# A change to a kernel

A Trainium2 kernel in raw Bass. Each change is traced through the code before it is run; then its result is given, and at the end why.

## The inputs

From the reference program:

~~~python
kernel_name = 'mk_decoder_postln_d1_seqx_r4_9ef18f'
~~~

The reference program's inputs, by name, type and shape:

~~~text
x: float32 [16, 128, 256]
ctx_1024: float32 [16, 128, 256]
L0_attn_wq_lin: float32 [256, 256]
L0_attn_bq_lin: float32 [256]
L0_attn_wk_lin: float32 [256, 256]
L0_attn_bk_lin: float32 [256]
L0_attn_wv_lin: float32 [256, 256]
L0_attn_bv_lin: float32 [256]
L0_attn_wq_loc: float32 [256, 256]
L0_attn_bq_loc: float32 [256]
L0_attn_wk_loc: float32 [256, 256]
L0_attn_bk_loc: float32 [256]
L0_attn_wv_loc: float32 [256, 256]
L0_attn_bv_loc: float32 [256]
L0_attn_wo: float32 [256, 256]
L0_attn_bo: float32 [256]
L0_attn_wg1: float32 [768, 256]
L0_attn_bg1: float32 [256]
L0_attn_wg2: float32 [256, 256]
L0_attn_bg2: float32 [256]
L0_attn_rel_bias: float32 [129, 16]
L0_attn_ln_g: float32 [256]
L0_attn_ln_b: float32 [256]
L0_xattn_Wq: float32 [256, 256]
L0_xattn_Wk: float32 [256, 256]
L0_xattn_Wv: float32 [256, 256]
L0_xattn_Wo: float32 [256, 256]
L0_ffn_router_weight: float32 [32, 256]
L0_ffn_router_bias: float32 [32]
L0_ffn_gate_w: float32 [32, 128, 256]
L0_ffn_up_w: float32 [32, 128, 256]
L0_ffn_down_w: float32 [32, 256, 128]
L0_ffn_shared_gate_w: float32 [256, 256]
L0_ffn_shared_up_w: float32 [256, 256]
L0_ffn_shared_down_w: float32 [256, 256]
~~~

## The kernel

This version passes the check below. Parts that the changes do not touch are left out, as marked.

~~~python
from contextlib import ExitStack
import concourse.bass as bass
import numpy as np
from concourse import mybir
F32 = mybir.dt.float32
F16 = mybir.dt.float16
BF16 = mybir.dt.bfloat16
ALU = mybir.AluOpType
ACT = mybir.ActivationFunctionType
AX_X = mybir.AxisListType.X
U32 = mybir.dt.uint32
P = 128
D = 256
KT = D // P
NB = 16
# ... lines 16 to 25 left out
EI = 128
EW = 6 * EI
PIECES = ((0, 1, 2), (3, 4))
NCH = NB // 2
FIRST_SH = 17
# ... lines 31 to 43 left out
NEG = -1e30
# ... lines 45 to 51 left out
C_SG, C_SU, C_SD = 1024, 1280, 1536
# ... lines 53 to 55 left out
FRONT_WORDS = 28 * D + 4 * VROW
# ... lines 57 to 63 left out
W_PIECES = [(0, c * WCHUNK, WCHUNK) for c in (*FIRST_PIECES, *range(NPROJ, W1COLS // WCHUNK))] + [(1, c, 228) for c in range(0, W2COLS, 228)]
# ... lines 65 to 68 left out
def wait(eng, sem, value):
    if not isinstance(value, int) or value > 0:
        eng.wait_ge(sem, value)
def live(n, count=NB):
# ... lines 73 to 75 left out
def unrolled(lag, step, count=NB):
    for i in range(count + lag):
        step(i, i % 2, i // 2)
class Turns:
    def __init__(self, orders, lags, reads, emptied, counts={}, every={}):
        self.orders, self.lags, self.reads, self.emptied, self.counts, self.every = orders, lags, reads, emptied, counts, every
    def wait(self, pe, use, n):
        i = n + self.lags[use]
        for order in self.orders:
            k = order.index(use) if use in order else 0
            while use in order and i + k // len(order) >= 0:
                k -= 1
                prev = order[k % len(order)]
                tile = i + k // len(order) - self.lags[prev]
                each = self.every.get(prev, 1)
                if 0 <= tile < self.counts.get(prev, NB) and (tile + 1) % each == 0:
                    pe.wait_ge(self.emptied[prev], self.reads.get(prev, 1) * (tile + 1) // each)
                    break
def decoder_kernel(nc, x, ctx_t, wcat, vecs, rowvecs, rel_bias, consts, masks, experts, rbias_d, out):
    es = ExitStack()
    with es:
        def sb(name, shape, dt=F32, st=es):
            return st.enter_context(nc.sbuf_tensor(name, shape, dt))
        stage_sems = []
        def sem(name):
            stage_sems.append(nc.alloc_semaphore(name=name))
            return stage_sems[-1]
        banks = [es.enter_context(nc.psum_tensor(f"bank{i}", [P, 512], F32)) for i in range(8)]
# ... lines 104 to 118 left out
        front = sb("front", [P, FRONT_WORDS], F16)
# ... lines 120 to 142 left out
        front_filled = {u: sem(f"xps_{u}") for u in ("XT", "XPQ", "XPK", "XPV")}
        front_emptied = {u: sem(f"xrd_{u}") for u in ("XT", "XPQ", "XPK", "XPV")}
# ... lines 145 to 158 left out
        with ExitStack() as st:
# ... lines 160 to 221 left out
            LAGS = {"PJ3": 3, "P0": 4, "PJ4": 2, "P1": 4, "KV0": 4, "KV1": 4, "PJ1": 3, "TT": 5, "WO": 7, "S0": 3, "S1": 3, "S2": 3,
                    "S3": 3, "Z2": 6, "P2": 4, "PJ2": 2, "PJ5": 2, "T": 0, "P3": 4, "Z1": 5, "NUM": 4}
            ORDERS = [["PJ4", "S3"],
# ... lines 225 to 255 left out
            with nc.Block() as block:
                @block.sync
                def _(sp):
                    def piece(c):
                        t, col, width = W_PIECES[c]
# ... lines 261 to 290 left out
                def _(pool):
# ... lines 292 to 304 left out
                    def low_part(c):
                        t, col, width = W_PIECES[c]
# ... lines 307 to 426 left out
                def _(act):
                    def high_part(c):
                        t, col, width = W_PIECES[c]
                        act.wait_ge(w_in[c % WB], 16 * (c // WB + 1))
                        act.activation(w_parts[0][t][:, :, col:col + width], wst[:, c % WB, :, 0:width], ACT.Copy).then_inc(w_hi_done, 1)
                    for c in range(3):
                        t, col, width = W_PIECES[c]
# ... lines 434 to 482 left out
                    def exps(n, g):
                        if live(n):
                            act.wait_ge(sc_part[g], (GH - 1) * (n + 1))
                            act.wait_ge(sc_rd[g], n + 1)
                            for j in range(GH):
                                done = act.activation(sc[:, g, j], sc[:, g, j], ACT.Exp, bias=mn[:, n % 2, g, j:j + 1], scale=-1.0)
# ... lines 489 to 602 left out
                def _(dve):
                    def low_part(c):
                        t, col, width = W_PIECES[c]
# ... lines 606 to 674 left out
                    def maxes(n, g):
                        if live(n):
# ... lines 677 to 680 left out
                            for j in range(GH):
                                dve.tensor_tensor_reduce(
                                    out=sc[:, g, j], in0=sc_bank[g][:, j * P:(j + 1) * P], in1=rel[:, g, j],
                                    scale=-1.0, scalar=-NEG, op0=ALU.add, op1=ALU.min, accum_out=mn[:, n % 2, g, j:j + 1]
# ... lines 685 to 743 left out
                            dve.scalar_tensor_tensor(xk_lo[:, n, :, b], front_room["XPK"][:, 0:D].rearrange("p (k t) -> p k t", k=KT), par[:, b:b + 1],
                                                     xk_hi[:, n, :, b], ALU.mult, ALU.subtract).then_inc(front_emptied["XPK"], 1)
# ... lines 746 to 786 left out
                def _(pe):
# ... lines 788 to 790 left out
                    def scores(n):
                        if live(n):
# ... lines 793 to 797 left out
                            for m in range(KT):
                                for t, (qq, kk) in enumerate(((q_hi, k_hi), (q_hi, k_lo), (q_lo, k_hi))):
                                    for j in range(NG):
                                        r = slice(32 * j, 32 * j + 32)
                                        done = pe.matmul(sc_bank[j][:, m * 2 * P:(m + 1) * 2 * P], qq[r, s, m],
# ... lines 803 to 887 left out
                    def gate1(n):
                        if live(n):
# ... lines 890 to 894 left out
                            for m in range(KT):
                                t = 0
                                for w, hp in ((w_hi, 0), (w_lo, 0), (w_hi, 1)):
                                    for k in range(6):
                                        part = (lwT_hi, lwT_lo)[hp][:, s, k] if k < 4 else hT[:, n, hp, k - 4]
                                        col = C_WG1 + (k // 2) * D + m * P
# ... lines 901 to 947 left out
                    W, C = (w2_hi, w2_lo), (c_hi, c_lo)
# ... lines 949 to 1007 left out
        c.sem, c.banks, c.x_rows, c.y_rows = sem, banks, x_rows, y_rows
        c.xs, c.xT, c.w_hi, c.w_lo = xs, hT, w2_hi, w2_lo
# ... lines 1010 to 1015 left out
        c.front_filled, c.front_emptied, c.front = front_filled, front_emptied, front
# ... lines 1017 to 1019 left out
        c.count = sb("count", [P, NE])
        c.pad_block, c.padded = pad_block, padded
        c.scattered = [sem(f"scattered{k}") for k in range(RR)]
        c.fill_row, c.fill_r, c.filled = sb("fill_row", [P, NE], U32), sem("fill_r"), [sem(f"filled{k}") for k in range(PAD_GROUPS)]
# ... lines 1024 to 1026 left out
def chain(eng, sem, per, n):
    done = [0]
    def link(instruction):
        done[0] += 1
        instruction.then_inc(sem, 1)
        eng.wait_ge(sem, per * n + done[0])
        assert done[0] <= per
# ... lines 1034 to 1036 left out
def cross_attention(nc, c, ctx_t, experts, consts, rbias_d, out):
    sem, banks, xs, w_hi, w_lo, ident, par, neghalf = c.sem, c.banks, c.xs, c.w_hi, c.w_lo, c.ident, c.par, c.neghalf
# ... lines 1039 to 1041 left out
    x1, x1T, cst, c_hi, c_lo = c.x1, c.x1T, c.cst, c.c_hi, c.c_lo
    xq_hi, xq_lo, xk_hi, xk_lo, xv, xv_heads = c.xq_hi, c.xq_lo, c.xk_hi, c.xk_lo, c.xv, c.xv_heads
    shared = c
# ... lines 1045 to 1053 stand in the diff
        xmv = s2("xmv", [P, 2, 2])
        xvar = s2("xvar", [P, 2, 1])
        xrstd = s2("xrstd", [P, 2, 1])
        xshift = s2("xshift", [P, 2, 1])
# ... lines 1058 to 1081 stand in the diff
            return room[u][:, 0:D].rearrange("p (k t) -> p k t", k=KT)
        def of_heads(u):
            return room[u][:, 0:D].rearrange("p (h d) -> p h d", h=NH)
# ... lines 1085 to 1127 left out
        with ExitStack() as until_tiles:
            def s2u(name, shape, dt=F32):
                return until_tiles.enter_context(nc.sbuf_tensor(name, shape, dt))
# ... lines 1131 to 1135 left out
        layer = expert_layer(nc, c, st, consts, out)
# ... lines 1137 to 1143 left out
        def pad_rows(eng, kind, first, end):
            eng.wait_ge(shared.fill_r, 1)
            eng.wait_ge(shared.padded, 32)
            _, rows = nc.values_load_multi_w_load_instructions(
                shared.fill_row[0:1, first:end], engines=[kind], min_val=0, max_val=NE * CAP - P,
                skip_runtime_bounds_check_because="an expert's rows start at a multiple of CAP and are at most CAP - P")
            for e, v in enumerate(rows, first):
                eng.dma_start(shared.x_rows[bass.ds(v, P), :].rearrange("(a b) w -> a (b w)", a=PAD_PARTS),
                              shared.pad_block.rearrange("(a b) w -> a (b w)", a=PAD_PARTS)).then_inc(shared.filled[e * PAD_GROUPS // NE], 16)
        with nc.Block() as block:
            @block.sync
            def _(sp):
# ... lines 1156 to 1163 left out
                def spread_rows(n):
                    if live(n):
                        q = n % RR
                        sp.wait_ge(xhl_lo, n + 1)
                        wait(sp, shared.scattered[q], 16 * TOPK * (n // RR))
                        sp.dma_start(rows4[:, q, :, 0:D], xhl[:, n % 4].bitcast(U32).rearrange("p s d -> p (s d)").unsqueeze(1).to_broadcast([P, TOPK, D])
                                     ).then_inc(spread[q], 16)
                for i in range(NB + 7):
                    context(i + 1)
                    spread_rows(i - 7)
# ... lines 1174 to 1180 stand in the diff
                for t, v in ((gsum[:, :, NGRP:], PAD), (grep[:], PAD), (cand[:, :, NE:], PAD), (crep[:], PAD)):
                    pool.memset(t, v).then_inc(ones_set, 1)
                def c_low(n):
                    if FRONT <= n < NB:
                        pool.wait_ge(chi_r, n + 1)
                        wait(pool, filled["XPK"], n - 1)
                        wait(pool, filled["XPV"], n - 1)
                        pool.tensor_tensor(c_lo[:, n % 2], cst[:, n % 2], c_hi[:, n % 2], ALU.subtract).then_inc(clo_r, 1)
                def we_low(n):
                    if live(n):
                        k = 0
                        for j, piece in enumerate(PIECES[k]):
                            pool.wait_ge(we_hi_done[k], len(PIECES[k]) * n + j + 1)
                            pool.tensor_tensor(pair(shared.we_lo, piece, n), arrived(piece), pair(shared.we_hi, piece, n), ALU.subtract
                                               ).then_inc(we_lo_done[k], 1)
                def pow_(n):
                    if live(n):
# ... lines 1198 to 1200 left out
                        pool.tensor_scalar(xvar[:, s], xmv[:, s, 1:2], LN_EPS, None, ALU.add).then_inc(xln_var, 1)
# ... lines 1202 to 1204 left out
                        pool.tensor_scalar(xshift[:, s], xmv[:, s, 0:1], xrstd[:, s], -1.0, ALU.mult, ALU.mult).then_inc(xln_shift, 1)
                def xhl_low(n):
                    if live(n):
                        pool.wait_ge(xhl_hi, n + 1)
                        pool.tensor_tensor(xhl[:, n % 4, 1], xs[:, n], xhl[:, n % 4, 0], ALU.subtract).then_inc(xhl_lo, 1)
# ... lines 1210 to 1233 left out
            def _(act):
# ... lines 1235 to 1266 left out
                def minT_(n):
                    if live(n):
# ... lines 1269 to 1271 left out
                        act.activation(minT[:], room["MT"][:].bitcast(BF16)[:, 0:P], ACT.Copy).then_inc(emptied["MT"], 1)
                def exps(n, g):
                    if live(n):
                        act.wait_ge(xscT_ps[g], n + 1)
                        wait(act, xpv_ps, 4 * n - 2 + 2 * (g // 2))
                        act.activation(pT[:, g], scT_bank[g][:].rearrange("p (h q) -> p h q", h=GH), ACT.Exp, scale=-1.0).then_inc(xp_r[g], 1)
                def oT_(n):
                    if live(n):
                        act.wait_ge(xpv_ps, 4 * (n + 1))
                        wait(act, xo_ps, n)
                        act.activation(oT[:], room["OT"][:], ACT.Copy).then_inc(emptied["OT"], 1)
                def aT_high(n):
                    if live(n):
                        act.wait_ge(filled["XT2"], n + 1)
                        wait(act, filled["XWO"], n - 1)
                        act.activation(aT[:, n % 2, 0], features("XT2"), ACT.Copy).then_inc(aThi_r, 1)
                def x2(n):
                    if live(n):
                        s = n % 2
                        act.wait_ge(xln_shift, n + 1)
                        act.activation(xs[:, n], room["XWO"][:, 0:D], ACT.Identity, scale=xrstd[:, s], bias=xshift[:, s]).then_inc(x2_ready, 1)
                def xhl_high(n):
                    if live(n):
                        act.wait_ge(x2_ready, n + 1)
                        wait(act, filled["TX"], n - 3)
                        wait(act, spread[(n - 4) % RR], 16 * ((n - 4) // RR + 1))
                        act.activation(xhl[:, n % 4, 0], xs[:, n], ACT.Copy).then_inc(xhl_hi, 1)
                def x2T_(n):
                    if live(n):
                        act.wait_ge(filled["TX"], n + 1)
                        act.activation(shared.xT[:, n], flipped("TX"), ACT.Copy).then_inc(emptied["TX"], 1)
                def logits_exp(n):
                    if live(n):
# ... lines 1305 to 1332 stand in the diff
                    exps(i - 3, 0)
                    exps(i - 3, 1)
                    exps(i - 3, 2)
# ... lines 1336 to 1343 stand in the diff
                dve.wait_ge(rc_in, 64)
                dve.wait_ge(ones_set, 4)
                dve.tensor_copy(shared.count[:], shared.first[:]).then_inc(count_set, 1)
# ... lines 1347 to 1352 left out
                def min_parts(n):
                    if live(n):
# ... lines 1355 to 1359 left out
                        dve.tensor_tensor(min_hl[:, :, GH:2 * GH], mnx[:, n % 2], min_hl[:, :, 0:GH], ALU.subtract).then_inc(min_lo_r, 1)
                def xk_low(n):
                    if FRONT <= n < NB:
                        wait(dve, xscT_ps[NG - 1], n - 1)
                        dve.wait_ge(xkhi_r, 2 * (n + 1))
                        for b in range(2):
                            dve.scalar_tensor_tensor(xk_lo[:, n % 2, :, b], features("XPK"), par[:, b:b + 1], xk_hi[:, n % 2, :, b],
                                                     ALU.mult, ALU.subtract).then_inc(emptied["XPK"], 1)
                def xq_low(n):
                    if FRONT <= n < NB:
                        dve.wait_ge(xqhi_r, n + 1)
                        dve.scalar_tensor_tensor(xq_lo[:, n % 2], features("XPQ"), -QK_SCALE, xq_hi[:, n % 2], ALU.mult, ALU.subtract
                                                 ).then_inc(emptied["XPQ"], 1)
                def x1T_low(n):
                    if FRONT_X <= n < NB:
                        dve.wait_ge(x1hi_r, n + 1)
                        dve.tensor_tensor(x1T[:, n % 2, 1], features("XT"), x1T[:, n % 2, 0], ALU.subtract).then_inc(emptied["XT"], 1)
# ... lines 1377 to 1379 left out
                        dve.tensor_tensor(aT[:, n % 2, 1], features("XT2"), aT[:, n % 2, 0], ALU.subtract).then_inc(emptied["XT2"], 1)
# ... lines 1381 to 1398 left out
                def st(n):
                    if live(n):
                        s = n % 2
                        dve.wait_ge(filled["XWO"], n + 1)
                        wait(dve, xln_mv, n - 1)
                        dve.bn_stats(xstats[:, s], room["XWO"][:, 0:D]).then_inc(xln_stat, 1)
                        dve.wait_ge(xln_stat, n + 1)
                        wait(dve, x2_ready, n - 1)
                        dve.bn_aggr(xmv[:, s], xstats[:, s]).then_inc(xln_mv, 1)
# ... lines 1408 to 1452 left out
                def weights(n):
                    if pair_done(n):
                        link = chain(dve, weight_step, WEIGHT_STEPS, n // 2)
                        dve.wait_ge(mask_step, MASK_STEPS * (n // 2 + 1))
                        link(dve.scalar_tensor_tensor(wraw[:], cout[:, :, 0:NE], TAKEN, score[:], ALU.is_equal, ALU.mult))
                        link(dve.tensor_reduce(wsum[:], wraw[:], AX_X, ALU.add))
                        link(dve.tensor_scalar(wsum[:], wsum[:], 1e-20, None, ALU.add))
                        link(dve.reciprocal(winv[:], wsum[:]))
                        link(dve.scalar_tensor_tensor(wt[:], wraw[:], ROUTE_SCALE, winv[:].unsqueeze(2).to_broadcast([P, 2, NE]), ALU.mult, ALU.mult))
                def places(n):
                    if pair_done(n):
                        link = chain(dve, place_step, PLACE_STEPS, n // 2)
                        dve.wait_ge(filled["CN"], n // 2 + 1)
                        link(dve.tensor_tensor(slots[:], room["CN"][:, 0:2 * NE].rearrange("p (s e) -> p s e", s=2),
                                               shared.count[:].unsqueeze(1).to_broadcast([P, 2, NE]), ALU.add))
                        dve.tensor_tensor(shared.count[:], room["CN"][:, 2 * NE:3 * NE], shared.count[:], ALU.add).then_inc(emptied["CN"], 1)
                        link(dve.tensor_tensor(ykey[:], slots[:], selc[:], ALU.mult))
                        dve.wait_ge(emptied["CN"], n // 2 + 1)
                def slots_(n):
                    if pair_done(n):
# ... lines 1473 to 1476 left out
                        dve.tensor_scalar(slot_ix[:, n - 1:n + 1], y8[:, :, 0:TOPK], -1.0, None, ALU.add).then_inc(slot_step, 1)
                        for b in (n - 1, n):
                            wait(dve, shared.scattered[b % RR], 16 * TOPK * (b // RR))
                            dve.tensor_copy(rows4[:, b % RR, :, D:D + 1], dest_f[:, b].unsqueeze(2)).then_inc(slot_step, 1)
                def payload(n):
                    if pair_done(n):
# ... lines 1483 to 1485 left out
                        dve.wait_ge(pay_step, start + 1)
                        dve.tensor_tensor(wpick[:], wpick[:], wt[:].unsqueeze(2).to_broadcast([P, 2, TOPK, NE]), ALU.mult).then_inc(pay_step, 1)
# ... lines 1488 to 1510 stand in the diff
                    mins(i - 3, 3)
                    rsx_(i - 5)
                    min_parts(i - 3)
                    ao_(i - 5)
# ... lines 1515 to 1525 stand in the diff
                    groups(i - 6)
# ... lines 1527 to 1533 stand in the diff
                        layer.count_tiles(dve)
                    if i == NB + 8:
                        layer.add_up_tiles(dve)
                    if i == NB + 9:
                        layer.tables(dve)
                layer.on_vector(dve)
            @block.tensor
            def _(pe):
                pe.wait_ge(shared.front_set, 4)
                pe.wait_ge(rc_in, 64)
                pe.wait_ge(shared.id16_r, 1)
                pe.wait_ge(shared.idb_r, 3 + GH)
                W = (w_hi, w_lo)
                C = (c_hi, c_lo)
                def products(u, lhs, rhs, tiles, width, first=True):
                    for m in range(tiles):
                        t = 0
                        for x_, y_ in ((0, 0), (0, 1), (1, 0)):
                            for k in range(KT):
                                last = pe.matmul(room[u][:, m * width:(m + 1) * width], lhs(x_, k, m), rhs(y_, k, m),
                                                 start=first and t == 0, stop=t == 5)
                                t += 1
                    last.then_inc(filled[u], 1)
                def flip(u, source):
                    for part in range(2):
                        for k in range(KT):
                            last = pe.transpose(flipped(u)[:, part, k], source[:, part, k * P:(k + 1) * P], shared.ident16[:])
                    last.then_inc(filled[u], 1)
                def x1_T(n):
                    if FRONT_X <= n < NB:
                        wait_turn(pe, "XT", n)
# ... lines 1565 to 1583 left out
                def scores(n, groups):
                    if live(n):
# ... lines 1586 to 1590 left out
                        for m in range(KT):
                            for t, (qq, kk) in enumerate(PRODUCTS):
                                for j in groups:
                                    r = slice(32 * j, 32 * j + 32)
                                    done = pe.matmul(sc_bank[j][:, m * 2 * P:(m + 1) * 2 * P], qq[r, s, m],
                                                     kk[r, s, m].rearrange("p b t -> p (b t)"), start=t == 0, stop=t == 2)
                                    if m == KT - 1 and t == 2:
                                        done.then_inc(xsc_ps[j], 1)
# ... lines 1599 to 1603 left out
                def scores_T(n, groups):
                    if live(n):
# ... lines 1606 to 1609 left out
                        for m in range(KT):
                            for b in range(2):
                                at = slice((2 * m + b) * P, (2 * m + b + 1) * P)
                                for t, (qq, kk) in enumerate(PRODUCTS):
# ... lines 1614 to 1616 left out
                                for j in groups:
                                    r = slice(32 * j, 32 * j + 32)
                                    done = pe.matmul(scT_bank[j][:, at], pick_min[r, 2 * m + b], minT[r], start=False, stop=True)
                                    if m == KT - 1 and b == 1:
                                        done.then_inc(xscT_ps[j], 1)
                def weighted(n, g, m):
                    if live(n):
                        if m == 0:
                            pe.wait_ge(xp_r[g], n + 1)
                            pe.wait_ge(xp_r[g + 1], n + 1)
# ... lines 1627 to 1632 stand in the diff
                            last = pe.matmul(room["OT"][VW * k:VW * (k + 1), r * P:(r + 1) * P],
                                             xv[:, n % 2, (4 * r + k) * (HD + 1):(4 * r + k) * (HD + 1) + VW], pT[:, j, 2 * m + b],
                                             start=True, stop=True)
                        last.then_inc(xpv_ps, 1)
                def heads_back(n):
                    if live(n):
                        pe.wait_ge(emptied["OT"], n + 1)
                        wait(pe, xpv_rd, n)
                        for r in range(4):
                            last = pe.transpose(o_bank[:, r * P:(r + 1) * P], oT[:, r * P:(r + 1) * P], ident[:])
                        last.then_inc(xo_ps, 1)
# ... lines 1644 to 1649 stand in the diff
                        last.then_inc(filled["XT2"], 1)
                def out_proj(n):
                    if live(n):
                        wait_turn(pe, "XWO", n)
                        pe.wait_ge(emptied["XT2"], n + 1)
                        pe.matmul(room["XWO"][:, 0:D], ident[:], xs[:, n], start=True, stop=False)
                        products("XWO", lambda s, k, m: aT[:, n % 2, s, k], lambda s, k, m: W[s][:, k, C_XO:C_XO + D], 1, D, first=False)
                def x2_T(n):
                    if live(n):
                        wait_turn(pe, "TX", n)
                        pe.wait_ge(xhl_lo, n + 1)
                        flip("TX", xhl[:, n % 4])
                def logits(n):
                    if live(n):
                        wait_turn(pe, "LG", n)
                        pe.wait_ge(emptied["TX"], n + 1)
                        t = 0
                        for x_, y_ in ((0, 0), (0, 1), (1, 0)):
                            for k in range(KT):
                                last = pe.matmul(room["LG"][:, 0:NE], shared.xT[:, n, x_, k], W[y_][:, k, C_RT:C_RT + NE], start=t == 0, stop=t == 5)
                                t += 1
                        last.then_inc(filled["LG"], 1)
                def counts(n):
                    if pair_done(n):
                        wait_turn(pe, "CN", n)
                        pe.wait_ge(mask_step, MASK_STEPS * (n // 2 + 1))
                        CN = room["CN"]
                        for at, parts in ((0, ((shared.tri16, 0),)), (NE, ((shared.tri16, 1), (shared.ones16, 0))), (2 * NE, ((shared.ones16, 0), (shared.ones16, 1)))):
# ... lines 1678 to 1701 stand in the diff
                    k_proj(i - 2)
                    weighted(i - 4, 0, 0)
# ... lines 1704 to 1712 left out
                    counts(i - 7)
                    scores_T(i - 3, (0, 1))
# ... lines 1715 to 1725 stand in the diff
                    pe.wait_ge(we_lo_done[k], len(PIECES[k]) * NB)
                layer.on_tensor(pe, lambda bank: bank is room["SD"] and pe.wait_ge(emptied["SD"], NCH))
def expert_layer(nc, c, st, consts, out):
    sem, banks, xs, W, ident, neghalf = c.sem, c.banks, c.xs, (c.w_hi, c.w_lo), c.ident, c.neghalf
    E = (c.we_hi, c.we_lo)
    U = 6
# ... lines 1732 to 1740 left out
    def s3(name, shape, dt=F32):
        return st.enter_context(nc.sbuf_tensor(name, shape, dt))
# ... lines 1743 to 1750 left out
    after = s3("after", [P, NE])
# ... lines 1752 to 1758 left out
    with ExitStack() as before_tail:
        def s3t(name, shape, dt=F32):
            return before_tail.enter_context(nc.sbuf_tensor(name, shape, dt))
# ... lines 1762 to 1790 left out
    GT_BANK = [b[:].bitcast(F16)[:, 0:2 * D].rearrange("p (s k t) -> p s k t", s=2, k=KT) for b in banks[5:8]]
    TR_BANK = [b[:, D:D + P] for b in banks[5:8]]
    GU_BANK, DN_BANK = banks[0:3], banks[3:5]
# ... lines 1794 to 1796 left out
    ix_r = sem("ix_r")
# ... lines 1798 to 1804 left out
    def on_sync(sp, read_up_to, pad_rows):
        for q in range(RR):
            sp.wait_ge(c.scattered[q], 16 * TOPK * len(range(q, NB, RR)))
        sp.wait_ge(c.padded, 32)
        rows = [e * CAP for e in range(NE)]
        for n in range(NT):
            if n in LATE_PADS:
                pad_rows(*LATE_PADS[n])
            if n < NE and n % (NE // PAD_GROUPS) == 0:
                sp.wait_ge(c.filled[n * PAD_GROUPS // NE], 16 * NE // PAD_GROUPS)
            if n == NE:
                sp.wait_ge(tab_ready, 2)
            if n >= NE and n % REGS == 0:
                _, rows = nc.values_load_multi_w_load_instructions(
                    tile_row[0:1, n - NE:n - NE + REGS], engines=[mybir.EngineType.SP], min_val=0, max_val=NE * CAP,
                    skip_runtime_bounds_check_because="the table's rows are at most NE * CAP")
            if n < G:
                read_up_to((4 * RW * (n + 1) - 1) // (2 * 2 * KT * P))
            if by_expert(n - G):
                sp.wait_ge(yo_r, n - G + 1)
            elif by_table(n - G):
                sp.wait_ge(eh_r, n - G + 1)
                sp.wait_ge(ix_r, n - G + 1)
            sp.dma_start(xg[:, n % G], c.x_rows[bass.ds(rows[n % REGS] if n >= NE else rows[n], P), :]).then_inc(gathered[n % G], 16)
        for q in range(YO):
            sp.wait_ge(stored[q], 16 * len(range(q, NT, YO)))
        for n in range(NB):
            wait(sp, ya_r, n - YS + 1)
            wait(sp, yb_r, n - YS + 1)
            sp.dma_start(yg[:, n % YS], c.y_rows[n * P * TOPK:(n + 1) * P * TOPK, :].rearrange("(p k) d -> p (k d)", k=TOPK)
                         ).then_inc(y_in[n % YS], 16)
        for p in range(4):
# ... lines 1837 to 1844 stand in the diff
            n = i
            if live(n):
                pool.wait_ge(y_in[n % YS], 16 * (n // YS + 1))
                wait(pool, ysum_ps, n - 1)
                pool.tensor_tensor(ya[:, n % 2], yg[:, n % YS, 0:D], yg[:, n % YS, D:2 * D], ALU.add).then_inc(ya_r, 1)
# ... lines 1850 to 1855 left out
    def on_scalar(act):
        def tile(i, s, h):
            n = i - L_GT
            if live(n, NT):
# ... lines 1860 to 1863 left out
                act.activation(gT[:, n % U], GT_BANK[n % len(GT_BANK)], ACT.Copy).then_inc(gt_r, 1)
            for n in due(i, L_HI):
                wait(act, dn_ps, n - U + 1)
                if by_expert(n):
                    act.wait_ge(eh_r, n + 1)
                    act.activation(eh_hi[:, n % U], eh[:, n % U], ACT.Copy).then_inc(ehhi_r, 1)
                else:
                    act.wait_ge(tr_ps, n - NE + 1)
                    act.wait_ge(gt_ps, min(n + L_TR + 1, NT))
                    act.activation(eh_hi[:, n % U], TR_BANK[(n + L_TR) % len(TR_BANK)], ACT.Copy).then_inc(ehhi_r, 1)
# ... lines 1874 to 1917 left out
    def on_vector(dve):
# ... lines 1919 to 1952 left out
        def final(i, p, h):
# ... lines 1954 to 1959 left out
            if live(n):
# ... lines 1961 to 1969 left out
                dve.tensor_scalar(fvar[:, q], fmv[:, n % 4, 1:2], LN_EPS, None, ALU.add).then_inc(f_var, 1)
            n = i - 2
            if live(n):
                dve.wait_ge(f_rstd, n + 1)
                wait(dve, fin_r, n - 3)
                dve.tensor_scalar(fshift[:, n % 4], fmv[:, n % 4, 0:1], frstd[:, n % 4], -1.0, ALU.mult, ALU.mult).then_inc(fshift_r, 1)
        unrolled(2, final)
    def on_tensor(pe, shared_done):
        def products(o, lhs, rhs, tiles, width):
            for m in range(tiles):
                t = 0
                for x_, y_ in ((0, 0), (0, 1), (1, 0)):
                    for k in range(KT):
                        done = pe.matmul(o[:, m * width:(m + 1) * width], lhs(x_, k, m), rhs(y_, k, m),
                                         start=t == 0, stop=t == 5)
                        t += 1
            return done
        owners = [e * EI for e in range(NE)]
        def tile(i, s, h):
# ... lines 1989 to 1992 left out
            if live(n, NT):
                if n == NE:
                    pe.wait_ge(tab_ready, 2)
                if n >= NE and n % REGS == 0:
                    _, values = nc.values_load_multi_w_load_instructions(
                        tile_e[0:1, n - NE:n - NE + REGS], engines=[mybir.EngineType.PE], min_val=0, max_val=(NE - 1) * EI,
                        skip_runtime_bounds_check_because="the table's values are at most (NE - 1) * EI")
# ... lines 2000 to 2005 stand in the diff
                             ).then_inc(gu_ps, 1)
                else:
                    t = 0
                    for x_, y_ in ((0, 0), (1, 0), (0, 1)):
                        for k in range(KT):
                            done = pe.matmul(GU_BANK[n % len(GU_BANK)][:, 0:2 * EI].rearrange("p (m w) -> p m w", m=2), gT[:, n % U, x_, k],
                                             E[y_][k][:, :, bass.ds(e, EI)], start=t == 0, stop=t == 5)
                            t += 1
                    done.then_inc(gu_ps, 1)
            wait(pe, gt_r, min(i - len(GT_BANK) + 1, NT))
# ... lines 2016 to 2019 left out
                pe.wait_ge(eh_r, n + 1)
                pe.transpose(TR_BANK[i % len(TR_BANK)], eh[:, n % U], ident[:]).then_inc(tr_ps, 1)
# ... lines 2022 to 2029 stand in the diff
                                            c.ident16[:])
                done.then_inc(gt_ps, 1)
            for n in due(i, L_DN):
                e = owners[n]
                H = (eh_hi, eh_lo)
# ... lines 2035 to 2038 left out
                for t, (x_, y_) in enumerate(((0, 0), (1, 0), (0, 1))):
                    done = pe.matmul(DN_BANK[n % 2][:, 0:D].rearrange("p (h w) -> p h w", h=2), H[x_][:, n % U], E[y_][KT][:, :, bass.ds(e, EI)],
                                     start=t == 0, stop=t == 2)
                done.then_inc(dn_ps, 1)
# ... lines 2043 to 2050 left out
    layer = Shared()
    layer.on_sync, layer.on_gpsimd, layer.on_scalar, layer.on_vector, layer.on_tensor = on_sync, on_gpsimd, on_scalar, on_vector, on_tensor
    layer.count_tiles, layer.add_up_tiles, layer.tables = count_tiles, add_up_tiles, tables
    return layer
# ... lines 2055 to 2095 left out
~~~

## The check

Each version is built for the chip and then run in the instruction-level simulator with its race detector on. The run must end, and the outputs must be finite and agree with the reference within bounds. A version can fail by a data race, a semaphore race, a deadlock, NaN or inf, wrong values, a read of memory that it has not written, or a refusal by the build. The simulator fills memory that was never written with NaN and refuses most reads of bytes that still belong to an earlier tile.

## Change 1, to the kernel above

~~~diff
--- before.py
+++ after.py
@@ -1045,9 +1045,9 @@
     with ExitStack() as st:
         def s2(name, shape, dt=F32):
             return st.enter_context(nc.sbuf_tensor(name, shape, dt))
-        shid = c.front[:, 0:4 * D].bitcast(F32).rearrange("p (b k t) -> p b k t", b=2, k=KT)
-        sh_hi = c.front[:, 4 * D:6 * D].rearrange("p (b k t) -> p b k t", b=2, k=KT)
-        sh_lo = c.front[:, 6 * D:8 * D].rearrange("p (b k t) -> p b k t", b=2, k=KT)
+        shid = c.front[:, 0:4 * D].bitcast(F32)
+        sh_hi = c.front[:, 4 * D:6 * D].rearrange("p (k b t) -> p k b t", b=2, k=KT)
+        sh_lo = c.front[:, 6 * D:8 * D].rearrange("p (k b t) -> p k b t", b=2, k=KT)
         mnx = s2("mnx", [P, 2, NG, GH])
         rsx = s2("rsx", [P, 2, NH])
         xstats = s2("xstats", [P, 2, 6])
@@ -1058,24 +1058,24 @@
         o_bank, shared_banks = banks[4], banks[0:4] + banks[5:8]
         o_heads = o_bank[:].rearrange("p (h d) -> p h d", h=NH)
         LAGS = {"XT": 0, "XPQ": 2, "XPK": 2, "XPV": 3, "S0": 3, "S1": 3, "S2": 3, "S3": 3, "MT": 3, "T0": 3, "T1": 3, "T2": 3, "T3": 3,
-                "OT": 4, "XT2": 5, "XWO": 5, "TX": 6, "LG": 6, "CN": 7, "GU0": FIRST_SH, "GU1": FIRST_SH, "SD": FIRST_SH + 1}
+                "OT": 4, "XT2": 5, "XWO": 5, "TX": 6, "LG": 6, "CN": 7, "SD": FIRST_SH + 1}
         ORDERS = [["S0", "TX", "LG", "T0"],
-                  ["S1", "XT2", "T1", "GU1"],
-                  ["S2", "XPV", "T2"],
+                  ["S1", "XT2", "T1"],
+                  ["S2", "XPV", "T2", "SD"],
                   ["S3", "MT", "T3"],
-                  ["OT", "GU0"],
+                  ["OT"],
                   ["XPQ", "CN", "XWO"],
-                  ["XPK", "XT", "SD"]]
+                  ["XPK", "XT"]]
         room = {u: shared_banks[[u in order for order in ORDERS].index(True)] for u in LAGS}
         sc_bank, scT_bank = [room[f"S{g}"] for g in range(NG)], [room[f"T{g}"] for g in range(NG)]
         x2_ready = sem("x2_ready")
         assert all(room[u] is bank for u, bank in (("XPQ", banks[6]), ("XPK", banks[7]), ("XPV", banks[2])))
         filled = {u: c.front_filled[u] if u in c.front_filled else sem(f"xps_{u}") for u in LAGS}
         emptied = {u: x2_ready if u == "XWO" else c.front_emptied[u] if u in c.front_emptied else sem(f"xrd_{u}") for u in LAGS}
-        wait_turn = Turns(ORDERS, LAGS, {"XPK": 2, "GU0": 2, "GU1": 2}, emptied, {"GU0": NCH, "GU1": NCH, "SD": NCH}, {"CN": 2}).wait
+        wait_turn = Turns(ORDERS, LAGS, {"XPK": 2}, emptied, {"SD": NCH}, {"CN": 2}).wait
+        gate_ps, up_ps, tanh_r, gate_rd, up_rd = sem("gate_ps"), sem("up_ps"), sem("tanh_r"), sem("gate_rd"), sem("up_rd")
         shhi_r, shlo_r = sem("shhi_r"), sem("shlo_r")
-        def gate_up(b, j):
-            return room[f"GU{b}"][:, j * D:(j + 1) * D].rearrange("p (k t) -> p k t", k=KT)
+        GATE_BANK, UP_BANK = (room["OT"], room["S1"]), (room["XPK"], room["S3"])
         def flipped(u):
             return room[u][:].bitcast(F16)[:, 0:2 * D].rearrange("p (s k t) -> p s k t", s=2, k=KT)
         def features(u):
@@ -1174,7 +1174,7 @@
                     expert(i - 5, 1)
                     expert(i - 2, 0)
                 pad_rows(sp, mybir.EngineType.SP, 0, 16)
-                layer.on_sync(sp, lambda batch: sp.wait_ge(filled["GU1"], min(batch, NB - 1) // 2 + 1),
+                layer.on_sync(sp, lambda batch: sp.wait_ge(up_ps, min(batch, NB - 1) // 2 + 1),
                               lambda first, end: pad_rows(sp, mybir.EngineType.SP, first, end))
             @block.gpsimd
             def _(pool):
@@ -1305,28 +1305,28 @@
                         act.wait_ge(filled["LG"], n + 1)
                         wait(act, score_step, SCORE_STEPS * (n // 2 - 1) + 1)
                         act.activation(rt_e[:, n % 2], room["LG"][:, 0:NE], ACT.Exp, scale=-1.0).then_inc(emptied["LG"], 1)
-                def sh_gate(n, b):
+                def sh_gate(n):
                     if live(n, NCH):
-                        act.wait_ge(filled[f"GU{b}"], n + 1)
+                        act.wait_ge(gate_ps, n + 1)
                         wait(act, shlo_r, n)
-                        act.activation(shid[:, b], gate_up(b, 0), ACT.Silu).then_inc(emptied[f"GU{b}"], 1)
+                        act.activation(shid, GATE_BANK[n % 2][:], ACT.Tanh, scale=0.5).then_inc(tanh_r, 1)
                 def sh_high(n):
                     if live(n, NCH):
-                        act.wait_ge(emptied["GU0"], 2 * (n + 1))
-                        act.wait_ge(emptied["GU1"], 2 * (n + 1))
+                        act.wait_ge(up_rd, n + 1)
                         wait(act, filled["SD"], n)
-                        act.activation(sh_hi[:], shid[:], ACT.Copy).then_inc(shhi_r, 1)
+                        act.activation(sh_hi[:].rearrange("p k b t -> p (k b t)"), shid, ACT.Copy).then_inc(shhi_r, 1)
                 for i in range(NB + 11):
-                    sh_high(i - FIRST_SH - 1)
                     we_high(i - 4, 0)
                     x2(i - 6)
                     xhl_high(i - 6)
+                    sh_gate(i - FIRST_SH - 1)
                     xk_high(i - 2)
                     xq_high(i - 2)
                     minT_(i - 3)
                     x2T_(i - 6)
                     aT_high(i - 5)
                     logits_exp(i - 6)
+                    sh_high(i - FIRST_SH - 1)
                     xv_(i - 3)
                     c_high(i - 1)
                     we_high(i - 6, 1)
@@ -1336,8 +1336,6 @@
                     exps(i - 3, 3)
                     x1T_high(i)
                     oT_(i - 4)
-                    sh_gate(i - FIRST_SH, 0)
-                    sh_gate(i - FIRST_SH, 1)
                 layer.on_scalar(act)
             @block.vector
             def _(dve):
@@ -1488,23 +1486,28 @@
                         dve.wait_ge(pay_step, start + 2)
                         for s, b in ((0, n - 1), (1, n)):
                             dve.tensor_reduce(rows4[:, b % RR].bitcast(F32)[:, :, D + 1], wpick[:, s], AX_X, ALU.add).then_inc(pay_step, 1)
-                def sh_mult(n, b):
+                def sh_mult(n):
                     if live(n, NCH):
-                        dve.wait_ge(emptied[f"GU{b}"], 2 * n + 1)
-                        dve.tensor_tensor(shid[:, b], gate_up(b, 1), shid[:, b], ALU.mult).then_inc(emptied[f"GU{b}"], 1)
+                        dve.wait_ge(tanh_r, n + 1)
+                        dve.scalar_tensor_tensor(shid, shid, 1.0, GATE_BANK[n % 2][:], ALU.add, ALU.mult).then_inc(gate_rd, 1)
+                        dve.wait_ge(up_ps, n + 1)
+                        dve.wait_ge(gate_rd, n + 1)
+                        dve.scalar_tensor_tensor(shid, shid, 0.5, UP_BANK[n % 2][:], ALU.mult, ALU.mult).then_inc(up_rd, 1)
                 def sh_low(n):
                     if live(n, NCH):
                         dve.wait_ge(shhi_r, n + 1)
                         wait(dve, filled["SD"], n)
-                        dve.tensor_tensor(sh_lo[:], shid[:], sh_hi[:], ALU.subtract).then_inc(shlo_r, 1)
+                        dve.tensor_tensor(sh_lo[:].rearrange("p k b t -> p (k b t)"), shid, sh_hi[:].rearrange("p k b t -> p (k b t)"), ALU.subtract
+                                          ).then_inc(shlo_r, 1)
                 def sh_add(n):
                     if live(n, NCH):
                         dve.wait_ge(filled["SD"], n + 1)
                         dve.tensor_tensor(xs[:, 2 * n:2 * n + 2], room["SD"][:].rearrange("p (b d) -> p b d", b=2), xs[:, 2 * n:2 * n + 2], ALU.add
                                           ).then_inc(emptied["SD"], 1)
                 for i in range(NB + 11):
-                    sh_mult(i - FIRST_SH - 1, 0)
-                    sh_mult(i - FIRST_SH - 1, 1)
+                    late = i > NB + 2
+                    if not late:
+                        sh_mult(i - FIRST_SH - 1)
                     mins(i - 3, 0)
                     mins(i - 3, 1)
                     mins(i - 3, 2)
@@ -1515,11 +1518,16 @@
                     xk_low(i - 2)
                     xq_low(i - 2)
                     aT_low(i - 5)
+                    if late:
+                        sh_mult(i - FIRST_SH - 1)
+                        sh_low(i - FIRST_SH - 1)
+                        st(i - 5)
                     weights(i - 7)
                     places(i - 7)
                     if i == NB + 6:
                         dve.tensor_scalar(shared.fill_row[:], shared.count[:], -1.0, None, ALU.add).then_inc(shared.fill_r, 1)
-                    sh_low(i - FIRST_SH - 1)
+                    if not late:
+                        sh_low(i - FIRST_SH - 1)
                     slots_(i - 7)
                     payload(i - 7)
                     scores_(i - 6)
@@ -1527,7 +1535,8 @@
                     picks(i - 6)
                     chosen(i - 6)
                     we_low(i - 6)
-                    st(i - 5)
+                    if not late:
+                        st(i - 5)
                     x1T_low(i)
                     sh_add(i - FIRST_SH - 1)
                     if i == NB + 7:
@@ -1627,6 +1636,8 @@
                         if g == 0 and m == 0:
                             pe.wait_ge(emptied["XPV"], n + 1)
                             wait_turn(pe, "OT", n)
+                            if n == FIRST_SH - 3:
+                                pe.wait_ge(gate_rd, 1)
                         r = 2 * m + g // 2
                         for k in range(4):
                             j, b = g + k // 2, k % 2
@@ -1644,6 +1655,8 @@
                 def ao_T(n):
                     if live(n):
                         wait_turn(pe, "XT2", n)
+                        if n == FIRST_SH - 3:
+                            pe.wait_ge(gate_rd, 2)
                         pe.wait_ge(xpv_rd, n + 1)
                         for k in range(KT):
                             last = pe.transpose(features("XT2")[:, k], ao[:, n % 2, k * P:(k + 1) * P], ident[:])
@@ -1678,24 +1691,33 @@
                             for t, (sums, b) in enumerate(parts):
                                 done = pe.matmul(CN[:, at:at + NE], sums[:], selc[:, b], start=t == 0, stop=t == len(parts) - 1)
                         done.then_inc(filled["CN"], 1)
-                def sh_in(n, b):
+                def sh_in(n):
                     if live(n, NCH):
-                        wait_turn(pe, f"GU{b}", n)
-                        for j, col in enumerate((C_SG, C_SU)):
+                        if n % 2 == 0:
+                            pe.wait_ge(emptied["OT"], min(n + FIRST_SH - 3, NB))
+                            pe.wait_ge(emptied["XPK"], 2 * NB)
+                        else:
+                            pe.wait_ge(emptied["T1"], NB)
+                            pe.wait_ge(emptied["T3"], NB)
+                            pe.wait_ge(emptied["XT2"], min(n + FIRST_SH - 4, NB))
+                        wait(pe, gate_rd, n - 1)
+                        wait(pe, up_rd, n - 1)
+                        for bank, col, ps in ((GATE_BANK[n % 2], C_SG, gate_ps), (UP_BANK[n % 2], C_SU, up_ps)):
                             for m in range(KT):
                                 t = 0
                                 for x_, y_ in ((0, 0), (1, 0), (0, 1)):
                                     for k in range(KT):
-                                        done = pe.matmul(gate_up(b, j)[:, m], W[x_][:, k, col + m * P:col + (m + 1) * P], shared.xT[:, 2 * n + b, y_, k],
+                                        done = pe.matmul(bank[:, m * 2 * P:(m + 1) * 2 * P].rearrange("p (b t) -> p b t", b=2),
+                                                         W[x_][:, k, col + m * P:col + (m + 1) * P], shared.xT[:, 2 * n:2 * n + 2, y_, k],
                                                          start=t == 0, stop=t == 5)
                                         t += 1
-                        done.then_inc(filled[f"GU{b}"], 1)
+                            done.then_inc(ps, 1)
                 def sh_out(n):
                     if live(n, NCH):
                         H = (sh_hi, sh_lo)
                         wait_turn(pe, "SD", n)
                         pe.wait_ge(shlo_r, n + 1)
-                        products("SD", lambda s, k, m: H[s][:, m, k], lambda s, k, m: W[s][:, k, C_SD:C_SD + D], 2, D)
+                        products("SD", lambda s, k, m: H[s][:, k, m], lambda s, k, m: W[s][:, k, C_SD:C_SD + D], 2, D)
                 for i in range(NB + 10):
                     scores(i - 3, (0, 1, 2, 3))
                     heads_back(i - 5)
@@ -1715,11 +1737,10 @@
                     scores_T(i - 3, (2, 3))
                     out_proj(i - 5)
                     x1_T(i)
+                    sh_in(i - FIRST_SH)
                     sh_out(i - FIRST_SH - 1)
-                    sh_in(i - FIRST_SH, 0)
-                    sh_in(i - FIRST_SH, 1)
-                for u in ("CN", "LG", "GU0", "GU1"):
-                    pe.wait_ge(emptied[u], {"CN": NB // 2, "LG": NB, "GU0": 2 * NCH, "GU1": 2 * NCH}[u])
+                for done, count in ((emptied["CN"], NB // 2), (emptied["LG"], NB), (gate_rd, NCH), (up_rd, NCH)):
+                    pe.wait_ge(done, count)
                 pe.wait_ge(xpv_rd, NB)
                 for k in range(2):
                     pe.wait_ge(we_hi_done[k], len(PIECES[k]) * NB)
@@ -1837,8 +1858,8 @@
             sp.wait_ge(sent[p], 16 * NB // 4)
     def on_gpsimd(pool):
         for n in range(NT):
+            pool.wait_ge(ix_r, n + 1)
             pool.wait_ge(yo_r, n + 1)
-            pool.wait_ge(ix_r, n + 1)
             pool.indirect_dma_start(c.y_rows, bass.IndirectOffsetOnAxis(ap=ix[:, n % IX], axis=0),
                                     yo[:, n % YO], None, bounds_check=NDEST - 1, oob_is_err=False).then_inc(stored[n % YO], 16)
         def final(i, p, h):
@@ -2000,6 +2021,8 @@
                     owners.extend(values)
                 e = owners[n]
                 pe.wait_ge(gt_r, n + 1)
+                if n < len(GU_BANK):
+                    shared_done(GU_BANK[n])
                 wait(pe, eh_r, n - len(GU_BANK) + 1)
                 if by_expert(n):
                     products(GU_BANK[n % len(GU_BANK)], lambda s_, k, m: E[s_][k][:, m, bass.ds(e, EI)], lambda s_, k, m: gT[:, n % U, s_, k], 2, P
@@ -2022,8 +2045,6 @@
             n = i
             if live(n, NT):
                 pe.wait_ge(gathered[n % G], 16 * (n // G + 1))
-                if n < len(GT_BANK):
-                    shared_done(banks[5 + n])
                 for part in range(2):
                     for k in range(KT):
                         done = pe.transpose(GT_BANK[n % len(GT_BANK)][:, part, k], xg.bitcast(F16)[:, n % G, (part * KT + k) * P:(part * KT + k + 1) * P],
~~~

### Trace

1. The diff, hunk by hunk.
 - Views: `shid` becomes flat [P, 512]; `sh_hi` and `sh_lo` become (k b t).
 - Banks: GU0 and GU1 leave LAGS and ORDERS, and SD moves to S2's bank. `GATE_BANK` is the banks of OT and S1, `UP_BANK` the banks of XPK and S3. Five new semaphores appear: gate_ps, up_ps, tanh_r, gate_rd, up_rd.
 - SP: the lambda waits on `up_ps`.
 - ACT: `sh_gate` uses Tanh and has one call per pair; `sh_high` waits on `up_rd`; both calls move.
 - DVE: `sh_mult` is two instructions; `late = i > NB + 2` moves `sh_mult`, `sh_low` and `st`.
 - PE: `weighted` and `ao_T` gain a `gate_rd` wait at n == FIRST_SH - 3; `sh_in` and `sh_out` are rewritten; the end waits change.
 - Experts: two gpsimd waits swap; `shared_done` moves from the GT banks to GU_BANK.

2. Layout and values. `shared_banks` is banks 0 to 3 and 5 to 7, one per ORDERS row. OT is therefore bank 5, S1 and XT2 bank 1, XPK bank 7, S3 bank 3, SD bank 2. The front assert for XPQ 6, XPK 7, XPV 2 still holds. `shid` is 4*D fp16, so 512 fp32, matching one 2 KiB bank. Column order in a bank is m, b, t, the same as k, b, t of `sh_hi`. `sh_out` with `H[s][:, k, m]` takes feature half k and block m. Tanh(0.5 g), plus 1, times g, times 0.5, times up equals silu(g)*up. Each `scalar_tensor_tensor` has one PSUM tensor input, within the VectorE limit that the Trainium skill gives on its PSUM page. Values close.

3. Accumulation in a bank. The m = 0 group finishes (t = 5) before the m = 1 group starts with start=True. The second start clears bits and not data, and the first group takes no more adds. Closed.

4. Even pairs. n = 0 is issued at PE i = 17. It waits `emptied["OT"]` 14: `weighted(13)` belongs to i = 17, earlier in the body. It also waits `emptied["XPK"]` 32: `k_proj(15)` is at i = 17 and `xk_low(15)` at DVE i = 17. The bank 5 product must survive until read, while OT tile 14 comes at i = 18. `weighted(14)` waits `gate_rd` 1, given by `sh_mult(0)`. On DVE at i = 18, `late` is 18 > 18, false, so `sh_mult(0)` is first in the body. It needs `tanh_r` 1 from ACT's `sh_gate(0)` at i = 18, behind only `we_high(14, 0)`, `x2(12)` and `xhl_high(12)`, which rest on work of PE i = 17. This wait is met. n = 2 at i = 19 waits for OT 16 and for both read counters at 1. Closed.

5. Odd pairs. n = 1 at PE i = 18 writes banks 1 and 3. It waits T1 16 and T3 16, whose tiles 15 belong to i = 18, and `emptied["XT2"]` min(14, 16) = 14. DVE's `aT_low(13)` at i = 18 gives that last count, after `sh_mult(0)`. So `sh_in(1)` goes out, and `gate_ps` and `up_ps` reach 2. The T semaphores' increments go by `xp_r`, whose alias line is left out.

6. Question: does the guard on XT2 tile 14, which shares bank 1 with gate pair 1, get its count? In `ao_T`, `if n == FIRST_SH - 3: pe.wait_ge(gate_rd, 2)` applies to n = 14. `gate_rd` is incremented once per `sh_mult`, so the value 2 needs `sh_mult(1)`. On DVE, `sh_mult(i - FIRST_SH - 1)` with argument 1 is at i = 19. There `late` is 19 > 18, true, so the call at the top is skipped. The body runs `mins`, `rsx_`, `min_parts`, `ao_`, `xk_low`, `xq_low`, then `aT_low(i - 5)`, and only after that `if late: sh_mult(...)`.

7. What `aT_low(14)` needs at DVE i = 19. Its instruction reads `features("XT2")` and `aT[:, n % 2, 0]`. Its own wait stands in a left-out line. The high half comes from ACT's `aT_high(14)`, which does `act.wait_ge(filled["XT2"], n + 1)`, here 15, before incrementing `aThi_r`. The 15th increment of `filled["XT2"]` is at the end of `ao_T(14)`. An `aT_low` that did not wait for the high half would race from the first tile, and the starting kernel passes with this instruction, so the wait for `aThi_r` 15 is the only workable reading.

8. The loop. PE stands in `ao_T(14)` at `gate_rd` >= 2, with the value at 1 from `sh_mult(0)`. ACT gets through `sh_gate(1)`, so `tanh_r` is 2, and then stops in `aT_high(14)` at `filled["XT2"]` 15. DVE stops in `aT_low(14)`, before `sh_mult(1)`. Nothing else increments `gate_rd`. VectorE's queue is strict FIFO by the Trainium skill's PSUM page, so `sh_mult(1)` cannot pass the stalled instruction. The cycle is PE to DVE to ACT to PE, independent of timing.

9. Could the PE call index of `ao_T` break it? The guard is on n, not i, so the requirement that tile 14 follow `sh_mult(1)` stays wherever the call stands. The DVE order of `aT_low(14)` before `sh_mult(1)` is fixed by printed lines. No escape.

10. Earlier stops? `weighted(14)` closed in step 4. `sh_low(0)` and `sh_high(0)` at i = 18 need `up_rd` 1 and `shhi_r` 1; ACT's `sh_high(0)` stands before `exps(15, ...)` but needs only `sh_mult(0)`, which is done. SD tile 0 in bank 2 waits on the T2 turn through ORDERS. Nothing blocks before XT2 tile 14.

11. Rest. At the experts, `shared_done(GU_BANK[n])` for n = 2 hits bank 2 = SD and waits `emptied["SD"]` 8. Banks 1, 5 and 7 are covered by the `gate_rd` and `up_rd` waits of NCH. On gpsimd both waits remain, in another order. These close, but the run does not reach them.

12. Weighing. Values, bank handover and the tail close. The one fault is certain on every schedule: at iteration 19 the tensor engine waits for a second `gate_rd`, which the vector engine places behind `aT_low(14)`, which in turn needs that tensor work. The forecast is a deadlock, with no race or bad value before it.

Verdict before the run: it deadlocks (chance of passing: 4 in 100).

### Result

The version deadlocked.

~~~text
DeadlockException: Deadlock detected!
simulate(): machine quiescent with 7 timeline(s) still parked — deadlock:
  Core 0: DVE waits for ACT, ACT waits for PE, PE waits for DVE.
  Core 0: DVE is stuck at I-13199 (TensorTensor, kernel.py:1378): aThi_r (Sem183) is 14 and must be >= 15. ACT I-10964 (Activation, kernel.py:1287) would add 1, but comes 1 instruction after I-10963, where ACT is stuck; 1 more instruction would add to it.
  Core 0: ACT is stuck at I-10963 (EventSemaphore, just before kernel.py:1287): xps_XT2 (Sem141) is 14 and must be >= 15. PE I-17910 (Matmult, kernel.py:1662) would add 1, but comes 2 instructions after I-17908, where PE is stuck; 1 more instruction would add to it.
  Core 0: PE is stuck at I-17908 (EventSemaphore, just before kernel.py:1662): gate_rd (Sem165) is 1 and must be >= 2. DVE I-13201 (TensorScalarPtr, kernel.py:1492) would add 1, but comes 1 instruction after I-13199, where DVE is stuck; 6 more instructions would add to it.
  Core 0: SP is stuck at I-8105 (DMACopy, kernel.py:1163): we_lo_done1 (Sem176) is 26 and must be >= 28. DVE I-13254 (TensorTensor, kernel.py:1384) would add 1, but comes 36 instructions after I-13199, where DVE is stuck; 5 more instructions would add to it.
  Core 0: PL is stuck at I-9475 (EventSemaphore, just before kernel.py:1201): xln_mv (Sem185) is 14 and must be >= 15. DVE I-13213 (BNStatsAggregate, kernel.py:1405) would add 1, but comes 9 instructions after I-13199, where DVE is stuck; 1 more instruction would add to it.
~~~

## Trying a fix

Steps 6 to 8 found it: DVE holds `aT_low(14)` for `aThi_r` 15, ACT `aT_high(14)` for `xps_XT2` 15, PE `ao_T(14)` for `gate_rd` 2. The fault is `late = i > NB + 2`. A threshold of NB + 3 would still put `st(15)` before `places(13)`, whose `emptied["CN"]` 7 `out_proj(15)` awaits.

~~~diff
--- before.py
+++ after.py
@@ -1506,5 +1506,5 @@
                                           ).then_inc(emptied["SD"], 1)
                 for i in range(NB + 11):
-                    late = i > NB + 2
+                    late = i > NB + 4
                     if not late:
                         sh_mult(i - FIRST_SH - 1)
~~~

At i = 19 `sh_mult(1)` now comes first; it needs only `sh_in(1)` of PE i = 18 and an early `sh_gate(1)`, so `gate_rd` reaches 2. At i = 20 `places(13)` precedes `st(15)`, so `emptied["CN"]` reaches 7 before `out_proj(15)` is needed. From i = 21 the late order stands and no `st` tile is live. No count or space changes. The remaining risk is a hidden fault in left-out lines or in the expert tail. Chance of passing: 83 in 100.

The patched version passed the check.

The pass confirms that the patched order ends the loop; it was not run on a chip. This is a cure, with the `gate_rd` guards kept. It gives up part of the change: the late order starts with pair 3, and the late `st` never acts on a live tile. The NB + 3 claim follows from `Turns` and the left-out `pair_done`, likely true for odd n; no run tested it. No other printed place needs mending.

## Why change 1 failed

A guard for one tile on a reader's counter holds only if that reader stands ahead of everything in its queue that needs the tile. That follows from the order of the calls and from the strict FIFO queue that the Trainium skill's PSUM page gives VectorE. Before the change, XT2 took turns in bank 1 with GU1, whose `sh_mult` stood first in the vector body.

A chip would hang too, since the cycle follows from the code's waits; a chip run was not made.

The trace in hindsight. The cause reached is the reported one. Step 6 decided it and step 8 closed the cycle.

Step 7 inferred the left-out wait of `aT_low`, and the message confirms it. Step 5 left the T1 and T3 increments to an unprinted alias; the result shows no stop there, since PE got past `sh_in(1)` to `ao_T(14)`. Step 10's claim that nothing blocks earlier is borne out as well. In the failing run the values of step 2 were not compared with the reference, and the expert banks of step 11 were not reached; the patched version keeps those lines and passes. Step 12 speaks of one fault. By `Turns`, the late `st(15)` ahead of `places(13)` at i = 20 likely forms a second loop, which the failing run did not reach and the patched order avoids.

To carry over. When a change makes one engine wait on a reader's counter so that a bank can be shared, find that reader in its own queue at that iteration, and check that nothing ahead of it needs, directly or through another engine, the product of the tile being held back.
